# A change to a kernel

A Trainium2 kernel in Tile for eight cores. Each change is traced through the code before it is run; then its result is given, and at the end why.

## The inputs

From the reference program:

~~~python
kernel_name = 'mk_seq_postln_d1_jaxref_r8_d7400a'
~~~

The reference program's inputs, by name, type and shape, before any split over the cores:

~~~text
L0_attn_x: bfloat16 [4, 512, 128]
L0_attn_qkv_w: bfloat16 [384, 128]
L0_attn_qkv_b: bfloat16 [384]
L0_attn_fc_w: bfloat16 [128, 128]
L0_attn_fc_b: bfloat16 [128]
L0_ffn_w1_w: bfloat16 [512, 128]
L0_ffn_w1_s: bfloat16 [512]
L0_ffn_w2_w: bfloat16 [512, 128]
L0_ffn_w2_s: bfloat16 [512]
L0_ffn_h1_w: bfloat16 [512, 512]
L0_ffn_h1_s: bfloat16 [512]
L0_ffn_h2_w: bfloat16 [512, 512]
L0_ffn_h2_s: bfloat16 [512]
L0_ffn_w3_w: bfloat16 [128, 512]
L0_ffn_w3_s: bfloat16 [128]
~~~

## The kernel

This version passes the check below. Lines that stand in the diff are not repeated here, as marked.

~~~python
import contextlib
import math
import concourse.bass as bass
import concourse.tile as tile
from concourse import mybir
from concourse.libnrt import ArmIdentity
from concourse.kernels.custom_comms.operand import get_peer_info
AF = mybir.ActivationFunctionType
OP = mybir.AluOpType
AX = mybir.AxisListType
ENG = mybir.EngineType
F32 = mybir.dt.float32
BF = mybir.dt.bfloat16
SCALE = 8 ** -0.5
EPS = 1e-5
SHIFT = 70.0 / SCALE
ARMS = 128
GROW = 1.0234375
L_MIN = 1e-34
def input_shard_spec():
    batch = ("core_a", "core_b")
    spec = {"L0_attn_x": (batch, None, None)}
    for n in ("w1", "w2"):
        spec[f"L0_ffn_{n}_w"] = (batch, None)
        spec[f"L0_ffn_{n}_s"] = (batch,)
    for n in ("h1", "h2"):
        spec[f"L0_ffn_{n}_w"] = (batch, "hbm")
        spec[f"L0_ffn_{n}_s"] = (batch,)
    return spec
def _rank_addr(arm, r):
    want = arm.logical - arm.logical % 8 + r
    for k in range(ARMS):
        a = ArmIdentity(k, n=ARMS)
        if a.logical == want and a.pa.rid == arm.pa.rid:
            return a.pa
    raise ValueError(want)
def kernel(tc, ins, outs):
# ... lines 38 to 44 stand in the diff
        with contextlib.ExitStack() as spool:
            k.pss = spool.enter_context(tc.psum_pool(name="pss", bufs=2))
            with tc.manual_schedule(engines=order):
                k.start()
                k.front()
            with tc.manual_schedule(engines={ENG.Activation}):
                k.attend()
                spool.close()
                k.clear()
                with tc.collective(replica_groups=[list(range(8))], shared_outs=[k.every[:]], sems=1) as cc, \
                        tc.psum_pool(name="pst", bufs=4, reuse_waits="tile") as k.pst:
                    k.cc = cc
                    k.tail()
        o2 = out[:, :, :].rearrange("b (r p t) e -> p (b r) t e", r=2, p=128)
        nc.sync.dma_start(out=o2[:, 0], in_=k.mine[:])
        nc.sync.dma_start(out=o2[:, 1:8], in_=k.every[:, 1:8])
class _Kernel:
    def __init__(self, tc, nc, ins, cst, wrk, ps, pp):
        self.tc, self.nc, self.ins, self.cst, self.wrk, self.ps, self.pp = tc, nc, ins, cst, wrk, ps, pp
    def c(self, shape, name, dt=BF):
        return self.cst.tile(shape, dt, name=name)
    def ld(self, eng, shape, name, src):
        t = self.c(shape, name)
        eng.dma_start(out=t[:], in_=src)
        return t
    def start(self):
        nc, ins, g, v = self.nc, self.ins, self.nc.gpsimd, self.nc.vector
        self.hb = nc.tensor.partition_id() % 2
        x = ins["L0_attn_x"]
        self.xk = self.ld(nc.sync, [128, 2, 2, 128], "xk", x[0, :, :].rearrange("(h p t) d -> p h t d", h=2, p=128))
        self.wn = self.ld(nc.scalar, [96, 4, 128], "wn", ins["L0_attn_qkv_w"][:, :].rearrange("(c p) d -> p c d", p=96))
        nc.scalar.preload_act_table_set("natural_log_exp_and_others")
        col = lambda n: ins[n].rearrange("(p o) -> p o", p=128)
        self.brow0 = self.ld(nc.sync, [1, 384], "brow0", ins["L0_attn_qkv_b"].rearrange("(o e) -> o e", o=1))
        self.raw = self.c([128, 768], "raw")
        self.sraw = self.c([128, 4], "sraw")
        o = 0
        for i, n in enumerate(("w1", "w2", "h1", "h2")):
            w = ins[f"L0_ffn_{n}_w"]
            nc.sync.dma_start(out=self.raw[:, o:o + w.shape[1]], in_=w[:, :])
            o += w.shape[1]
        for i, n in enumerate(("w1", "w2", "h1", "h2")):
            nc.sync.dma_start(out=self.sraw[:, i:i + 1], in_=col(f"L0_ffn_{n}_s"))
        self.s3 = self.ld(nc.sync, [128, 1], "s3", col("L0_ffn_w3_s"))
        self.n3 = self.ld(nc.sync, [128, 512], "n3", ins["L0_ffn_w3_w"][:, :])
        self.vb = self.c([128, 1], "vb")
        nc.sync.dma_start(out=self.vb[:], in_=ins["L0_attn_qkv_b"].rearrange("(h s j) -> h j s", s=3, j=8)[:, :, 2])
        self.fcw = self.ld(nc.sync, [128, 128], "fcw", ins["L0_attn_fc_w"][:, :])
        self.fcb = self.ld(nc.sync, [128, 1], "fcb", col("L0_attn_fc_b"))
        self.zz = self.c([128, 512], "zz")
        v.memset(self.zz[:], 0.0)
        self.wTp = self.c([128, 2, 8, 32], "wTp")
        v.memset(self.wTp[:], 0.0)
        self.bpad = self.c([1, 8, 32], "bpad")
        v.memset(self.bpad[:], 0.0)
        v.memset(self.bpad[:, :, 16:18], -SHIFT)
        self.one1 = self.c([1, 128], "one1")
# ... lines 102 to 107 stand in the diff
        g.memset(hm[:], 1.0)
        spr = self.c([128, 4, 2], "spr", F32)
        g.memset(spr[:], 0.0)
        self.selN = self.c([128, 4, 32], "selN")
        g.memset(self.selN[:], 0.0)
        g.affine_select(out=ident[:], in_=ident[:], compare_op=OP.not_equal, fill=1.0, base=0,
                        pattern=[[-1, 128]], channel_multiplier=1)
        g.affine_select(out=hm[:], in_=hm[:], compare_op=OP.is_ge, fill=0.0, base=0,
                        pattern=[[-32, 4], [-8, 2]], channel_multiplier=1)
        g.affine_select(out=hm[:], in_=hm[:], compare_op=OP.is_ge, fill=0.0, base=7,
                        pattern=[[32, 4], [8, 2]], channel_multiplier=-1)
        g.affine_select(out=spr[:], in_=spr[:], compare_op=OP.not_equal, fill=1.0, base=-16,
                        pattern=[[-32, 4], [-1, 2]], channel_multiplier=1)
        g.tensor_scalar(self.selN[:, :, 16:18], hm[:], GROW, None, op0=OP.mult)
        self.tiny = self.c([128, 1], "tiny", F32)
        g.memset(self.tiny[:], 1e-30)
        self.eps = self.c([128, 1], "eps", F32)
# ... lines 125 to 130 stand in the diff
        self.nhalf = self.c([128, 1], "nhalf", F32)
# ... lines 132 to 137 stand in the diff
        g.tensor_copy(self.mk[:], hs[:].unsqueeze(2).to_broadcast([128, 8, 128]))
        self.kneg = self.c([128, 1], "kneg", F32)
        v.tensor_reduce(out=self.kneg[:], in_=spr[:].rearrange("p g j -> p (g j)"), axis=AX.X, op=OP.add, negate=True)
    def dummy(self, k, n=256):
        for _ in range(k):
            self.nc.tensor.matmul(self.dm[:, 0:n], lhsT=self.zz[:, 0:128], rhs=self.zz[:, 0:n], start=True, stop=True)
# ... lines 144 to 158 stand in the diff
        for i in range(4):
            pe.transpose(wp[i // 2][:, 96 * (i % 2):96 * (i % 2) + 96], self.wn[:, i, :], ident[0:96, 0:96])
        qp0 = ps.tile([128, 258], F32, name="qp0", tag="o")
        for i in range(2):
            pe.matmul(qp0[:, 256 + i:257 + i], lhsT=self.bpad[:, 4 * i:4 * i + 4].rearrange("o g r -> o (g r)"),
                      rhs=self.one1[:, 0:1], start=True, stop=True)
        wpv = [w[:].rearrange("d (h a s j) -> d s h a j", a=2, s=3, j=8) for w in wp]
        wto = lambda q, i: wTp[:, q, 4 * i:4 * i + 4, 0:16].rearrange("d h (a j) -> d h a j", a=2)
        v.tensor_copy(wto(1, 0), wpv[0][:, 1])
        a.copy(wto(0, 0), wpv[0][:, 0])
        v.tensor_copy(wto(1, 1), wpv[1][:, 1])
        v.tensor_copy(wto(0, 1), wpv[1][:, 0])
        bcol = self.bcol = self.c([128, 2], "bcol", F32)
        v.tensor_copy(bcol[:], qp0[:, 256:258])
        wTv = self.c([128, 128], "wTv")
        for i in range(2):
            a.copy(wTv[:, 64 * i:64 * i + 64].rearrange("d (h j) -> d h j", j=8),
                   wp[i][:].rearrange("d (h s j) -> d s h j", s=3, j=8)[:, 2])
        kT = self.kT = [self.c([128, 512], f"kT{i}") for i in range(2)]
# ... lines 178 to 184 stand in the diff
        def qfin(i, t, src, ct):
            xq = wrk.tile([128, 128], BF, name=f"xq{i}{t}", tag="xq")
            if i == 0:
                v.scalar_tensor_tensor(out=xq[:], in0=src, scalar=bcol[:, 0:1], in1=ct, op0=OP.add, op1=OP.add)
            else:
                v.tensor_tensor(xq[:], src, ct, op=OP.add)
            for hq in range(2):
                v.tensor_tensor(qm[i][t][:, hq], xq[:].unsqueeze(1).to_broadcast([128, 4, 128]),
                                self.mk[:, 4 * hq:4 * hq + 4], op=OP.mult)
        qsq = [self.c([128, 256], f"qsq{i}") for i in range(2)]
        ksq = [self.c([128, 512], f"ksq{i}") for i in range(2)]
        k2 = [self.c([128, 1], f"k2{i}", F32) for i in range(2)]
        kp = self.pss.tile([128, 2, 512], F32, name="kp", tag="s")
        projk(0, kp[:, 0])
        projq(0, qp0[:, 0:256])
        vp = self.pss.tile([128, 2, 512], F32, name="vp", tag="s")
        projk(1, vp[:, 1])
        kn = ps.tile([128, 512], F32, name="kn0", tag="m")
        for w in (slice(0, 256), slice(256, 512)):
            a.activation(ksq[0][:, w], kp[:, 0, w], AF.Square)
            pe.matmul(kn[:, w], lhsT=selN, rhs=ksq[0][:, w], start=True, stop=True)
        a.activation(qsq[0][:], qp0[:, 0:256], AF.Square, bias=bcol[:, 0:1])
        a.activation(kT[0][:], kp[:, 0], AF.Identity, bias=self.kneg[:])
        qn0 = ps.tile([128, 256], F32, name="qn0", tag="m")
        pe.matmul(qn0[:], lhsT=selN, rhs=qsq[0][:], start=True, stop=True)
        v.tensor_reduce(out=k2[0][:], in_=kn[:], axis=AX.X, op=OP.max)
        v.tensor_scalar(kT[1][:], vp[:, 1], self.kneg[:], None, op0=OP.add)
        qp1 = ps.tile([128, 256], F32, name="qp1", tag="m")
        projq(1, qp1[:])
        self.dummy(2)
        for kt in range(4):
            pe.matmul(vp[:, 0, kt * 128:(kt + 1) * 128], lhsT=xT[:, kt * 128:(kt + 1) * 128], rhs=wTv[:], start=True, stop=True)
        lq = [self.c([128, 128], f"lq{t}", F32) for t in range(2)]
        ct = [self.c([128, 128], f"ct{t}") for t in range(2)]
        for t in range(2):
            a.activation(lq[t][:], qn0[:, 128 * t:128 * t + 128], AF.Ln, bias=self.tiny[:], scale=k2[0][:])
            a.activation(ct[t][:], lq[t][:], AF.Exp, scale=0.5)
        a.copy(vaug[:, :, :, 0:8], vp[:, 0].rearrange("p (k h j) -> p k h j", k=4, j=8))
        a.activation(ksq[1][:], kT[1][:], AF.Square)
        self.consts2()
        self.dummy(2)
        self.wprep()
        qfin(0, 0, qp0[:, 0:128], ct[0][:])
        self.S(0)
        self.S(1)
        self.oinit(0)
        self.wevac()
        qs1 = self.c([128, 256], "qs1", F32)
        v.tensor_scalar(qs1[:], qp1[:], bcol[:, 1:2], None, op0=OP.add)
        v.tensor_tensor(qsq[1][:], qs1[:], qs1[:], op=OP.mult)
        kn1 = ps.tile([128, 512], F32, name="kn1", tag="m")
        pe.matmul(kn1[:], lhsT=selN, rhs=ksq[1][:], start=True, stop=True)
        qn1 = ps.tile([128, 256], F32, name="qn1", tag="m")
        pe.matmul(qn1[:], lhsT=selN, rhs=qsq[1][:], start=True, stop=True)
        v.tensor_reduce(out=k2[1][:], in_=kn1[:], axis=AX.X, op=OP.max)
        qk1 = self.c([128, 256], "qk1", F32)
        v.tensor_scalar(qk1[:], qn1[:], k2[1][:], 1e-30, op0=OP.mult, op1=OP.add)
        qfin(0, 1, qp0[:, 128:256], ct[1][:])
        self.share()
        self.attend = lambda: self._attend(locals_)
        locals_ = dict(qfin=qfin, qk1=qk1, qs1=qs1)
    def _attend(self, d):
# ... lines 247 to 304 stand in the diff
    def clear(self):
        e = self.every[:].rearrange("p r t d -> p (r t d)")
        self.nc.gpsimd.tensor_scalar(e[:, 0:512], self.allw[:, 7, 0:512], 0.0, None, op0=OP.mult)
        for w in range(1, 4):
# ... lines 309 to 323 stand in the diff
        engines = [ENG.PE, ENG.Activation, ENG.DVE, ENG.Pool]
        self.good = self.nc.values_load(self.cnt[0:1, 0:1], engines=engines, min_val=0, max_val=256)
    def redo(self):
# ... lines 327 to 346 stand in the diff
    def lnx(self, t, y, nm):
        nc, wrk = self.nc, self.wrk
        j2 = wrk.tile([128, 129], BF, name=f"xj{nm}{t}", tag="j2")
        self.rx = wrk.tile([128, 1], F32, name=f"rx{nm}{t}", tag="rs")
        nc.scalar.activation(j2[:], y[:], AF.Square, scale=128 ** -0.5, accum_out=self.rx[:])
        nc.scalar.activation(self.rx[:], self.rx[:], AF.Ln)
        nc.scalar.activation(self.rx[:], self.rx[:], AF.Exp, scale=-0.5)
    def exact(self, t):
        nc, wrk, pe, v = self.nc, self.wrk, self.nc.tensor, self.nc.vector
        o = self.o[t] = self.ps.tile([128, 512], F32, name=f"xo{t}", tag="o")
        ov = o[:, 0:144].rearrange("p (h j) -> p h j", j=9)
# ... lines 358 to 364 stand in the diff
            v.tensor_tensor(qh[:], qs[:].unsqueeze(1).to_broadcast([128, 8, 128]),
                            self.hm[:].rearrange("p g j -> p (g j)").unsqueeze(2).to_broadcast([128, 8, 128]), op=OP.mult)
            for i in range(0, 8, 2):
                nm = wrk.tile([128, 2], F32, name=f"xm{t}{st}{i}", tag="xm")
                p = wrk.tile([128, 2, 512], BF, name=f"xp{t}{st}{i}", tag="xp")
                tp = self.pst.tile([128, 2, 4, 128], BF, name=f"xt{t}{st}{i}", tag="t")
                pT = wrk.tile([128, 2, 4, 128], BF, name=f"xpT{t}{st}{i}", tag="xpT")
                for j in range(2):
                    s = self.pst.tile([128, 512], F32, name=f"xs{t}{st}{i}{j}", tag="t")
                    pe.matmul(s[:], lhsT=qh[:, i + j], rhs=self.kT[st][:], start=True, stop=True)
                    v.tensor_reduce(out=nm[:, j:j + 1], in_=s[:], axis=AX.X, op=OP.max, negate=True)
                    nc.scalar.activation(p[:, j], s[:], AF.Exp, bias=nm[:, j:j + 1])
                    for k in range(4):
                        pe.transpose(tp[:, j, k], p[:, j, 128 * k:128 * k + 128], self.ident[:])
                v.tensor_copy(pT[:], tp[:])
                for j in range(2):
                    h = 8 * st + i + j
                    for k in range(4):
                        pe.matmul(ov[:, h], lhsT=pT[:, j, k], rhs=self.vaug[:, k, h], start=(k == 0 and h == 0),
                                  stop=(k == 3), skip_group_check=True)
    def consts2(self):
        g, s = self.nc.gpsimd, self
        s.cen = s.c([128, 128], "cen")
        g.tensor_scalar(s.cen[:], s.ident[:], 1.0 / 128, None, op0=OP.subtract)
        s.cen2 = s.c([128, 128], "cen2")
        g.tensor_scalar(s.cen2[:], s.cen[:], 2.0, None, op0=OP.mult)
        s.wt = {}
        f = s.c([128, 4], "sf", F32)
        g.tensor_copy(f[:], s.sraw[:])
        s.ws = s.c([128, 768], "ws")
        for i, (lo, hi) in enumerate(((0, 128), (128, 256), (256, 512), (512, 768))):
            g.tensor_scalar(s.ws[:, lo:hi], s.raw[:, lo:hi], f[:, i:i + 1], 0.5 if i == 1 else 1.0, op0=OP.mult, op1=OP.mult)
        f3 = s.c([128, 1], "sf3", F32)
        g.tensor_copy(f3[:], s.s3[:])
        s.w3s = s.c([128, 512], "ws3")
        g.tensor_scalar(s.w3s[:], s.n3[:], f3[:], None, op0=OP.mult)
    def wprep(self):
        nc = self.nc
        p = self.ps.tile([128, 5, 128], BF, name="pw", tag="m")
        nc.tensor.transpose(p[:, 0], self.ws[:, bass.ds(self.hb * 128, 128)], self.ident[:])
        for i in range(4):
            nc.tensor.transpose(p[:, 1 + i], self.ws[:, 256 + 128 * i:384 + 128 * i], self.ident[:])
        self.myw = self.c([128, 640], "myw")
        self.pw = p
    def wevac(self):
        self.nc.vector.tensor_copy(self.myw[:], self.pw[:].rearrange("p i f -> p (i f)"))
    def share(self):
        tc = self.tc
        self.allw = self.c([128, 8, 640], "allw")
        with tc.collective(replica_groups=[list(range(8))], shared_outs=[self.allw[:]], sems=1) as cc:
            cc.remote_dma_broadcast_einops(self.allw[:], self.myw[:], remote_sem=cc.sems[0], repeat="R p f -> S p R f")
            cc.wait_inc(cc.sems[0], 16, acquire=[self.allw[:]])
    def w12(self, i, c):
        return self.allw[:, 2 * c + i, 0:128]
# ... lines 419 to 460 stand in the diff
        fp = ps.tile([128, 128], F32, name="fp", tag="m")
        nc.tensor.matmul(fp[:], lhsT=self.fcw[:], rhs=self.cen[:], start=True, stop=True)
        fcT = self.wt["fc"] = self.c([128, 128], "fcT")
        nc.vector.tensor_copy(fcT[:], fp[:])
    def bprep(self):
        nc, ps = self.nc, self.ps
        bp = ps.tile([1, 128], F32, name="bp", tag="m")
        nc.tensor.matmul(bp[:], lhsT=self.vb[:], rhs=self.wt["fc"][:], start=True, stop=False)
        nc.tensor.matmul(bp[:], lhsT=self.fcb[:], rhs=self.cen[:], start=False, stop=True)
        self.brow = self.c([1, 128], "brow")
        nc.vector.tensor_copy(self.brow[:], bp[:])
    def w3prep(self):
        nc = self.nc
        p = self.ps.tile([128, 4, 128], F32, name="p3", tag="m")
        w3 = self.w3s
        for k in range(4):
            nc.tensor.matmul(p[:, k], lhsT=w3[:, 128 * k:128 * k + 128], rhs=self.cen[:], start=True, stop=True)
# ... lines 478 to 495 stand in the diff
        tp = ps.tile([128, 128], BF, name=f"tp{t}", tag="m")
        nc.tensor.transpose(tp[:], self.on[t][:].rearrange("p h j -> p (h j)"), self.ident[:])
        self.oT[t] = wrk.tile([128, 128], BF, name=f"oT{t}", tag="oT")
        nc.vector.tensor_copy(self.oT[t][:], tp[:])
    def fc(self, t):
        self.nc.tensor.matmul(self.y[t][:, 0:128], lhsT=self.oT[t][:], rhs=self.wt["fc"][:], start=False, stop=True)
    def rstd(self, t, y, nm):
        nc, wrk = self.nc, self.wrk
        j2 = wrk.tile([128, 129], BF, name=f"j{nm}{t}", tag="j2")
        ss = wrk.tile([128, 1], F32, name=f"ss{nm}{t}", tag="ss")
# ... lines 506 to 556 stand in the diff
                    self.nc.tensor.matmul(ps[hf][:, c], lhsT=self.wh(name, k, 2 * hf + c),
                                          rhs=src[k // 2][:, k % 2], start=(k == 0 and c == 0),
# ... lines 559 to 582 stand in the diff
            r = arm.logical % 8
            if r != 0:
                pi = get_peer_info(arm.pa, _rank_addr(arm, 0))
                cc.remote_dma(every[:, r], mine[:], remote_sem=cc.sems[0], pid=pi.peer_pid,
                              routing_id=pi.peer_routing_id, dma_engine_mask=pi.peer_dma_mask)
            else:
                tot = sum(bin(get_peer_info(_rank_addr(arm, k), arm.pa).peer_dma_mask).count("1") for k in range(1, 8))
                cc.wait_entry_barrier(synchronizes=[every[:]])
                cc.wait_inc(cc.sems[0], tot, acquire=[every[:]])
~~~

## The check

Each version is built for the chip and then run in the instruction-level simulator with its race detector on. The run must end, and the outputs must be finite and agree with the reference within bounds. A version can fail by a data race, a semaphore race, a deadlock, NaN or inf, wrong values, a read of memory that it has not written, or a refusal by the build. The simulator fills memory that was never written with NaN and refuses most reads of bytes that still belong to an earlier tile. Tile gives a tile its slot at its first write; tiles of one tag take their slots in the order in which the code first writes them, while other ready work may be reordered; a deadlock over slots is found when the kernel is built. The race detector takes semaphore waits and drains, with what follows from them, as order. Queue order serves between TensorE's matmuls and transposes, except in the row-tile case below; on another engine it does not order a compute instruction's write after an earlier compute instruction's read, whatever the distance. It also counts as data races, when nothing orders them, two engines on one PSUM bank and 32-partition quadrant, reads included; two matmuls from different row tiles of one tiling mode into one bank and quadrant; and two Pool instructions in which different Q7 cores both read or both write the same 16 partitions, the cores being counted from each operand's start partition. A wait on an engine's compute instruction covers its earlier compute instructions. Most reads of SBUF or PSUM bytes last written under another tensor's name are refused, padding included.

## Change 1, to the kernel above

~~~diff
--- before.py
+++ after.py
@@ -38,7 +38,7 @@
     nc = tc.nc
     out = outs[0]
     with tc.sbuf_pool(name="cst", bufs=1) as cst, tc.sbuf_pool(name="wrk", bufs=2) as wrk, \
-            tc.sbuf_pool(name="pp", bufs=3) as pp, \
+            tc.sbuf_pool(name="pp", bufs=1) as pp, \
             tc.psum_pool(name="ps", bufs=2) as ps:
         order = {ENG.PE, ENG.Activation, ENG.DVE, ENG.Pool, ENG.SP}
         k = _Kernel(tc, nc, ins, cst, wrk, ps, pp)
@@ -102,6 +102,9 @@
         v.memset(self.one1[:], 1.0)
         self.every = self.c([128, 8, 2, 128], "every")
         self.mine = self.c([128, 2, 128], "mine")
+        self.x1T = self.c([128, 256], "x1T")
+        self.r2 = [self.c([128, 2, 256], f"r2{i}") for i in range(2)]
+        self.pt3 = [self.c([128, 1088], f"p{i}") for i in range(3)]
         self.ident = ident = self.c([128, 128], "ident")
         g.memset(ident[:], 0.0)
         hm = self.hm = self.c([128, 4, 2], "hm", F32)
@@ -125,6 +128,10 @@
         g.memset(self.eps[:], EPS)
         self.onesc = self.c([128, 1], "onesc")
         g.memset(self.onesc[:], 1.0)
+        self.lm = self.c([128, 3], "lm", F32)
+        self.onesh = self.c([128, 1], "onesh")
+        g.memset(self.onesh[:], 1.0)
+        g.memset(self.onesh[64:128], 0.0)
         self.lrow = self.c([1, 16, 9], "lrow")
         g.memset(self.lrow[:], 0.0)
         g.memset(self.lrow[:, :, 8:9], 1e-37)
@@ -132,6 +139,8 @@
         g.memset(self.nhalf[:], -0.5)
         self.vaug = self.c([128, 4, 16, 9], "vaug")
         g.memset(self.vaug[:, :, :, 8:9], 1.0)
+        for p in self.pt3:
+            g.memset(p[:, 1024:1088], 0.0)
         hs = self.c([128, 8], "hs")
         g.tensor_tensor(hs[:], hm[:].rearrange("p g j -> p (g j)"), spr[:].rearrange("p g j -> p (g j)"), op=OP.add)
         self.mk = self.c([128, 8, 128], "mk")
@@ -144,15 +153,16 @@
     def front(self):
         nc, ps, wrk, v, a, pe = self.nc, self.ps, self.wrk, self.nc.vector, self.nc.scalar, self.nc.tensor
         ident, wTp, vaug = self.ident, self.wTp, self.vaug
-        self.sp, self.pt, self.o, self.x1T, self.ab, self.on, self.y, self.oT = {}, {}, {}, {}, {}, {}, {}, {}
+        self.dmk = None
+        self.sp, self.pt, self.o, self.ab, self.on, self.y, self.oT, self.x1 = {}, {}, {}, {}, {}, {}, {}, {}
         self.dm = ps.tile([128, 512], F32, name="dm", tag="o")
         pe.matmul(self.dm[:, 0:256], lhsT=self.zz[:, 0:128], rhs=self.zz[:, bass.ds(self.hb * 256, 256)], start=True, stop=True)
         self.dummy(3)
         xp = ps.tile([128, 512], BF, name="xp", tag="m")
         for i in range(4):
             pe.transpose(xp[:, i * 128:(i + 1) * 128], self.xk[:, i // 2, i % 2, :], ident[:])
-        self.xT = xT = self.c([128, 512], "xT")
-        v.tensor_copy(xT[:], xp[:])
+        self.xT = xT = self.c([128, 576], "xT")
+        v.tensor_copy(xT[:, 0:512], xp[:])
         a.copy(self.bpad[:, :, 0:16].rearrange("o h (a j) -> o h a j", a=2),
                self.brow0[:].rearrange("o (h a s j) -> o s h a j", a=2, s=3, j=8)[:, 0])
         wp = [ps.tile([128, 192], BF, name="wp0", tag="m"), self.pss.tile([128, 192], BF, name="wp1", tag="s")]
@@ -178,7 +188,7 @@
         qm = self.qm = [[self.c([128, 2, 4, 128], f"qm{i}{t}") for t in range(2)] for i in range(2)]
         selN = self.selN[:].rearrange("p g r -> p (g r)")
         def projk(i, dst):
-            pe.matmul(dst, lhsT=wTp[:, 1, 4 * i:4 * i + 4].rearrange("d g r -> d (g r)"), rhs=xT[:], start=True, stop=True)
+            pe.matmul(dst, lhsT=wTp[:, 1, 4 * i:4 * i + 4].rearrange("d g r -> d (g r)"), rhs=xT[:, 0:512], start=True, stop=True)
         def projq(i, dst):
             pe.matmul(dst, lhsT=wTp[:, 0, 4 * i:4 * i + 4].rearrange("d g r -> d (g r)"),
                       rhs=xT[:, bass.ds(self.hb * 256, 256)], start=True, stop=True)
@@ -247,58 +257,57 @@
         ps, v, a, pe = self.ps, self.nc.vector, self.nc.scalar, self.nc.tensor
         qfin, qk1, qs1 = (d[n] for n in "qfin qk1 qs1".split())
         ct1 = self.c([128, 256], "ct1")
-        def guard_s1_ln():
+        def guard_s1():
             a.activation(qk1[:], qk1[:], AF.Ln)
-        def guard_s1_act():
             a.activation(ct1[:], qk1[:], AF.Exp, scale=0.5)
         def qfin1(t):
             return lambda: qfin(1, t, qs1[:, 128 * t:128 * t + 128], ct1[:, 128 * t:128 * t + 128])
-        acts = {2: guard_s1_ln, 3: guard_s1_act}
+        acts = {2: guard_s1}
         fill = {
-            1: [self.fcprep], 2: [self.w3prep], 3: [self.bprep], 4: [qfin1(0)], 5: [qfin1(1)], 7: [lambda: self.ypre(0)],
-            11: [lambda: self.norm(0)], 12: [lambda: self.fc(0), lambda: self.ln1(0)], 14: [lambda: self.ypre(1)],
+            2: [qfin1(0)], 3: [self.fcprep], 4: [qfin1(1)], 5: [self.bprep], 6: [self.w3prep],
+            8: [lambda: self.ypre(0)], 9: [lambda: self.norm(0), lambda: self.low(0)],
+            10: [lambda: self.onT(0)], 11: [lambda: self.fc(0), lambda: self.ln1(0), lambda: self.ypre(1), lambda: self.norm(1), lambda: self.low(1)],
+            12: [lambda: self.onT(1), lambda: self.x1t(0)], 13: [lambda: self.fc(1), lambda: self.ln1(1), lambda: self.ypre(2)],
+            14: [lambda: self.x1t(1), lambda: self.keep(2)],
         }
-        mid = {14: lambda: self.onT(0)}
         with self.tc.manual_schedule(engines={ENG.PE, ENG.Activation}):
             for n in range(16):
                 self.EX(n)
                 if n in acts:
                     acts[n]()
-                if n == 11:
-                    self.AV(n)
                 if n + 2 < 16:
-                    self.S(n + 2, mid.get(n + 2))
-                if n != 11:
-                    self.AV(n)
+                    self.S(n + 2)
+                self.AV(n)
                 for f in fill.get(n, []):
                     f()
     def tail(self):
         a = self.nc.scalar
         a.preload_act_table_set("gelu_and_others")
-        self.norm(1)
-        self.x1t(0)
-        self.onT(1)
-        self.fc(1)
-        self.keep(self.pt[15], 2)
+        self.norm(2)
+        self.onT(2)
+        self.fc(2)
+        self.low(2)
         self.l12(0)
         self.flag()
-        g0 = self.glu(0)
-        self.ln1(1)
+        def late():
+            with self.tc.high_priority():
+                self.ln1(2)
+                self.x1t(2)
+        g0 = self.glu(0, late)
         p0 = self.hl(0, "h1", g0)
-        self.x1t(1)
         self.l12(1)
+        g1 = self.glu(1)
         r0 = self.gelu(0, "h1", p0)
-        g1 = self.glu(1)
+        p1 = self.hl(1, "h1", g1)
         p0 = self.hl(0, "h2", r0)
-        r0 = self.gelu(0, "h2", p0)
-        p1 = self.hl(1, "h1", g1)
-        f0 = self.fin(0, r0)
         r1 = self.gelu(1, "h1", p1)
+        self.gelu(0, "h2", p0)
+        p1 = self.hl(1, "h2", r1)
+        f0 = self.fin(0)
+        self.gelu(1, "h2", p1)
         self.ln2(0, f0)
-        p1 = self.hl(1, "h2", r1)
-        r1 = self.gelu(1, "h2", p1)
         self.count()
-        f1 = self.fin(1, r1)
+        f1 = self.fin(1)
         self.ln2(1, f1)
         self.redo()
         self.send()
@@ -309,15 +318,11 @@
             self.nc.gpsimd.tensor_copy(e[:, 512 * w:512 * w + 512], e[:, 0:512])
     def flag(self):
         nc, wrk, ps = self.nc, self.wrk, self.ps
-        lm = wrk.tile([128, 2], F32, name="lm", tag="lm")
-        for t in range(2):
-            ov = self.o[t][:, 0:144].rearrange("p (h j) -> p h j", j=9)
-            nc.vector.tensor_reduce(out=lm[:, t:t + 1], in_=ov[:, :, 8], axis=AX.X, op=OP.min)
-        ok = wrk.tile([128, 2], BF, name="ok", tag="ok")
-        nc.vector.tensor_scalar(ok[:], lm[:], L_MIN, None, op0=OP.is_ge)
         cp = ps.tile([1, 1], F32, name="cp", tag="m")
-        for t in range(2):
-            nc.tensor.matmul(cp[:], lhsT=self.onesc[:], rhs=ok[:, t:t + 1], start=(t == 0), stop=(t == 1))
+        ok = wrk.tile([128, 3], BF, name="ok", tag="ok")
+        nc.vector.tensor_scalar(ok[:], self.lm[:], L_MIN, None, op0=OP.is_ge)
+        for t in range(3):
+            nc.tensor.matmul(cp[:], lhsT=(self.onesh if t else self.onesc)[:], rhs=ok[:, t:t + 1], start=(t == 0), stop=(t == 2))
         self.cnt = wrk.tile([1, 1], mybir.dt.int32, name="cnt", tag="cnt")
         nc.vector.tensor_copy(self.cnt[:], cp[:])
     def count(self):
@@ -327,20 +332,22 @@
         tc, nc, wrk = self.tc, self.nc, self.wrk
         mine2 = self.c([128, 2, 128], "mine2")
         with tc.If(self.good < 256):
-            for t in range(2):
+            for t in range(3):
                 self.exact(t)
                 self.norm(t)
                 self.ypre(t)
                 self.onT(t)
                 self.fc(t)
                 self.lnx(t, self.y[t], "a")
-                self.x1 = wrk.tile([128, 128], BF, name=f"xx1{t}", tag="x1")
-                nc.vector.tensor_scalar(self.x1[:], self.y[t][:, 0:128], self.rx[:], None, op0=OP.mult)
+                self.diag(t, self.rx)
+                nc.vector.tensor_copy(self.x1[t][:], self.y[t][:, 0:128])
                 self.x1t(t)
+            for t in range(2):
                 self.l12(t)
                 r = self.gelu(t, "h1", self.hl(t, "h1", self.glu(t)))
-                r = self.gelu(t, "h2", self.hl(t, "h2", r))
-                f = self.fin(t, r)
+                self.gelu(t, "h2", self.hl(t, "h2", r))
+            for t in range(2):
+                f = self.fin(t)
                 self.lnx(t, f, "b")
                 nc.vector.tensor_scalar(mine2[:, t], f[:, 0:128], self.rx[:], None, op0=OP.mult)
             nc.gpsimd.tensor_copy(self.mine[:], mine2[:])
@@ -358,7 +365,7 @@
         for st in range(2):
             qp = self.ps.tile([128, 128], F32, name=f"xqp{t}{st}", tag="m")
             pe.matmul(qp[:], lhsT=self.wTp[:, 0, 4 * st:4 * st + 4].rearrange("d g r -> d (g r)"),
-                      rhs=self.xT[:, bass.ds(self.hb * 256 + t * 128, 128)], start=True, stop=True)
+                      rhs=self.xT[:, bass.ds(self.hb * 256 + self.off[t], 128)], start=True, stop=True)
             qs = wrk.tile([128, 128], BF, name=f"xqs{t}{st}", tag="xqs")
             v.tensor_scalar(qs[:], qp[:], self.bcol[:, st:st + 1], SCALE, op0=OP.add, op1=OP.mult)
             qh = wrk.tile([128, 8, 128], BF, name=f"xqh{t}{st}", tag="xqh")
@@ -419,42 +426,50 @@
     def wh(self, name, k, c):
         o = (128 if name == "h1" else 384) + 128 * (k % 2)
         return self.allw[:, 2 * c + k // 2, o:o + 128]
-    chunks = [(t, st, hq, kp) for st in range(2) for t in range(2) for hq in range(2) for kp in range(2)]
-    def S(self, n, mid=None):
+    off = (0, 128, 192)
+    col = (slice(0, 128), slice(128, 192), slice(192, 256))
+    batch = (slice(0, 192), slice(192, 256))
+    chunks = [(0, 0, h, k) for h in (0, 1) for k in (0, 1)] + [(1, 0, 0, 0), (1, 0, 0, 1)] + \
+        [(0, 1, h, k) for h in (0, 1) for k in (0, 1)] + [(t, st, 0, k) for t, st in ((1, 1), (2, 0), (2, 1)) for k in (0, 1)]
+    def S(self, n):
         t, st, hq, kp = self.chunks[n]
-        sp = self.sp[n] = self.pss.tile([128, 2, 4, 128], F32, name=f"s{n}", tag="s")
+        sp = self.sp[n] = self.pss.tile([128, 1024], F32, name=f"s{n}", tag="s")
+        qm = self.qm[st]
         for kk in range(2):
             k0 = (2 * kp + kk) * 128
-            if kk == 1 and mid:
-                mid()
-            self.nc.tensor.matmul(sp[:, kk], lhsT=self.kT[st][:, k0:k0 + 128], rhs=self.qm[st][t][:, hq], start=True, stop=True)
+            dst = sp[:, 512 * kk:512 * kk + 512]
+            if t == 0:
+                rhs = qm[0][:, hq]
+                dst = dst.rearrange("p (h q) -> p h q", h=4)
+            else:
+                o = self.off[t] - 128
+                rhs = qm[1][:].rearrange("p a g q -> p (a g) q")[:, :, o:o + 64]
+                dst = dst.rearrange("p (h q) -> p h q", h=8)
+            self.nc.tensor.matmul(dst, lhsT=self.kT[st][:, k0:k0 + 128], rhs=rhs, start=True, stop=True)
     def EX(self, n):
-        self.pt[n] = self.pp.tile([128, 2, 4, 128], BF, name=f"p{n}", tag="p")
-        self.nc.scalar.activation(self.pt[n][:], self.sp[n][:], AF.Exp, scale=SCALE)
+        self.pt[n] = self.pt3[n % 3]
+        self.nc.scalar.activation(self.pt[n][:, 0:1024], self.sp[n][:], AF.Exp, scale=SCALE)
     def oinit(self, t):
         self.o[t] = self.ps.tile([128, 512], F32, name=f"o{t}", tag="o")
         self.nc.tensor.matmul(self.o[t][:, 0:144], lhsT=self.one1[:, 0:128], rhs=self.lrow[:].rearrange("o h j -> o (h j)"),
                               start=True, stop=False, skip_group_check=True)
-    def keep(self, src, k):
-        dm = self.ps.tile([128, 512], F32, name="dmk", tag="o")
-        w = src[:]
-        if len(w.shape) == 4:
-            w = w[:, 0].rearrange("p h q -> p (h q)")
-        else:
-            w = w.rearrange("p c q -> p (c q)")
-        n = w.shape[1]
+    def keep(self, k):
+        if self.dmk is None:
+            self.dmk = self.ps.tile([128, 512], F32, name="dmk", tag="o")
         for _ in range(k):
-            self.nc.tensor.matmul(dm[:, 0:n], lhsT=self.zz[:, 0:128], rhs=w, start=True, stop=True)
+            self.nc.tensor.matmul(self.dmk[:], lhsT=self.zz[:, 0:128], rhs=self.zz[:], start=True, stop=True)
     def AV(self, n):
         t, st, hq, kp = self.chunks[n]
         if t not in self.o:
             self.oinit(t)
         ov = self.o[t][:, 0:144].rearrange("p (h j) -> p h j", j=9)
+        nh, w = (4, 128) if t == 0 else (8, 64)
         for kk in range(2):
-            for hh in range(4):
+            for hh in range(nh):
                 h = 8 * st + 4 * hq + hh
                 kt = 2 * kp + kk
-                self.nc.tensor.matmul(ov[:, h], lhsT=self.pt[n][:, kk, hh], rhs=self.vaug[:, kt, h],
+                q0 = 512 * kk + w * hh
+                self.nc.tensor.matmul(ov[:, h], lhsT=self.pt[n][:, q0:q0 + 128], rhs=self.vaug[:, kt, h],
                                       start=False, stop=(kt == 3), skip_group_check=True)
     def fcprep(self):
         nc, ps = self.nc, self.ps
@@ -478,18 +493,21 @@
         w = self.wt["3"] = self.c([128, 4, 128], "T3")
         nc.vector.tensor_copy(w[:], p[:])
     def norm(self, t):
-        nc, wrk, ps = self.nc, self.wrk, self.ps
+        nc, wrk = self.nc, self.wrk
         ov = self.o[t][:, 0:144].rearrange("p (h j) -> p h j", j=9)
+        self.on[t] = wrk.tile([128, 16, 8], BF, name=f"on{t}", tag="on")
         rc = wrk.tile([128, 16, 1], F32, name=f"rc{t}", tag="rc")
         nc.vector.reciprocal(rc[:], ov[:, :, 8:9])
-        on = wrk.tile([128, 16, 8], BF, name=f"on{t}", tag="on")
-        nc.vector.tensor_tensor(on[:], ov[:, :, 0:8], rc[:].to_broadcast([128, 16, 8]), op=OP.mult)
-        self.on[t] = on
+        nc.vector.tensor_tensor(self.on[t][:], ov[:, :, 0:8], rc[:].to_broadcast([128, 16, 8]), op=OP.mult)
+    def low(self, t):
+        ov = self.o[t][:, 0:144].rearrange("p (h j) -> p h j", j=9)
+        self.nc.vector.tensor_reduce(out=self.lm[:, t:t + 1], in_=ov[:, :, 8], axis=AX.X, op=OP.min)
     def ypre(self, t):
         nc, ps = self.nc, self.ps
         y = self.y[t] = ps.tile([128, 129], F32, name=f"y{t}", tag="m")
         nc.vector.memset(y[:, 128:129], (128 * EPS) ** 0.5)
-        nc.tensor.matmul(y[:, 0:128], lhsT=self.xT[:, bass.ds(self.hb * 256 + t * 128, 128)], rhs=self.cen2[:], start=True, stop=False)
+        nc.tensor.matmul(y[:, 0:128], lhsT=self.xT[:, bass.ds(self.hb * 256 + self.off[t], 128)], rhs=self.cen2[:],
+                         start=True, stop=False)
         nc.tensor.matmul(y[:, 0:128], lhsT=self.one1[:, 0:128], rhs=self.brow[:], start=False, stop=False)
     def onT(self, t):
         nc, wrk, ps = self.nc, self.wrk, self.ps
@@ -506,51 +524,70 @@
         nc.scalar.activation(j2[:], y[:], AF.Square, scale=128 ** -0.5, accum_out=ss[:])
         rs = wrk.tile([128, 1], F32, name=f"rs{nm}{t}", tag="rs")
         nc.gpsimd.tensor_tensor(rs[:], ss[:], self.nhalf[:], op=OP.pow)
-        return rs
+        ys = wrk.tile([128, 128], BF, name=f"ys{nm}{t}", tag="ys")
+        nc.scalar.copy(ys[:], y[:, 0:128])
+        return rs, ys
+    def diag(self, t, rs):
+        self.x1[t] = self.wrk.tile([128, 128], BF, name=f"ys{t}", tag="ys")
+        self.dg = self.wrk.tile([128, 128], BF, name=f"dg{t}", tag="dg")
+        self.nc.vector.tensor_scalar(self.dg[:], self.ident[:], rs[:], None, op0=OP.mult)
     def ln1(self, t):
         nc, wrk = self.nc, self.wrk
-        if t == 0:
-            st = wrk.tile([128, 6], F32, name="st", tag="st")
+        if t < 2:
+            st = wrk.tile([128, 6], F32, name=f"st{t}", tag="st")
             nc.vector.bn_stats(st[:], self.y[t][:, 0:128])
-            mv = wrk.tile([128, 2], F32, name="mv", tag="mv")
+            mv = wrk.tile([128, 2], F32, name=f"mv{t}", tag="mv")
             nc.vector.bn_aggr(mv[:], st[:])
             nc.vector.tensor_scalar(mv[:, 1:2], mv[:, 1:2], EPS, None, op0=OP.add)
-            rs = wrk.tile([128, 1], F32, name="rs0", tag="rs")
+            rs = wrk.tile([128, 1], F32, name=f"rs{t}", tag="rs")
             nc.gpsimd.tensor_tensor(rs[:], mv[:, 1:2], self.nhalf[:], op=OP.pow)
+            ys = wrk.tile([128, 128], BF, name=f"ys{t}", tag="ys")
+            nc.vector.tensor_copy(ys[:], self.y[t][:, 0:128])
         else:
-            rs = self.rstd(t, self.y[t], "a")
-        self.x1 = wrk.tile([128, 128], BF, name=f"x1{t}", tag="x1")
-        nc.vector.tensor_scalar(self.x1[:], self.y[t][:, 0:128], rs[:], None, op0=OP.mult)
+            rs, ys = self.rstd(t, self.y[t], "a")
+        self.diag(t, rs)
+        self.x1[t] = ys
     def x1t(self, t):
-        nc, wrk, ps = self.nc, self.wrk, self.ps
-        tp = ps.tile([128, 128], BF, name=f"xtp{t}", tag="m")
-        nc.tensor.transpose(tp[:], self.x1[:], self.ident[:])
-        self.x1T[t] = wrk.tile([128, 128], BF, name=f"x1T{t}", tag="x1T")
-        nc.vector.tensor_copy(self.x1T[t][:], tp[:])
+        nc, ps, w = self.nc, self.ps, 64 if t else 128
+        tp = ps.tile([128, 128], F32, name=f"xtp{t}", tag="m")
+        nc.tensor.matmul(tp[:, 0:w], lhsT=self.x1[t][:], rhs=self.dg[:, 0:w], start=True, stop=True)
+        nc.vector.tensor_copy(self.x1T[:, self.col[t]], tp[:, 0:w])
     def l12(self, t):
-        a = [self.pst.tile([128, 2, 128], F32, name=f"a{t}{hf}", tag="t") for hf in range(2)]
-        b = [(self.ps if t else self.pst).tile([128, 4, 128], F32, name=f"b{t}", tag="m" if t else "t")]
-        b = [b[0][:, 0:2], b[0][:, 2:4]]
+        w = self.batch[t].stop - self.batch[t].start
+        a = [self.pst.tile([128, 2, w], F32, name=f"a{t}{hf}", tag="t") for hf in range(2)]
+        if t == 0:
+            b = [self.pst.tile([128, 2, w], F32, name=f"b{t}{hf}", tag="t") for hf in range(2)]
+            b = [x[:] for x in b]
+        else:
+            b = self.ps.tile([128, 4, w], F32, name=f"b{t}", tag="m")
+            b = [b[:, 0:2], b[:, 2:4]]
         for i, dst, hf in ((0, a[0], 0), (0, a[1], 1), (1, b[0], 0), (1, b[1], 1)):
             for c in range(2):
-                self.nc.tensor.matmul(dst[:, c], lhsT=self.w12(i, 2 * hf + c), rhs=self.x1T[t][:], start=True, stop=True)
-        self.ab[t] = a, b
-    def glu(self, t):
+                self.nc.tensor.matmul(dst[:, c], lhsT=self.w12(i, 2 * hf + c), rhs=self.x1T[:, self.batch[t]], start=True, stop=True)
+        self.ab[t] = a, b, w
+    def glu(self, t, hook=None):
         nc, wrk = self.nc, self.wrk
-        a, b = self.ab[t]
-        new = lambda n, hf, dt: wrk.tile([128, 2, 128], dt, name=f"{n}{t}{hf}", tag=f"{n}{hf}")
+        a, b, w = self.ab[t]
+        new = lambda n, hf, dt: wrk.tile([128, 2, w], dt, name=f"{n}{t}{hf}", tag=f"{n}{hf}{t}")
         th = [new("th", hf, F32) for hf in range(2)]
         u, bs, gt = ([new(n, hf, BF) for hf in range(2)] for n in ("u", "bs", "g"))
-        for hf in range(2):
+        def tanh(hf):
             nc.scalar.activation(th[hf][:], a[hf][:], AF.Tanh, scale=0.5)
-        for hf in range(2):
+        def side(hf):
             nc.scalar.copy(bs[hf][:], b[hf])
+        def prod1(hf):
             nc.vector.scalar_tensor_tensor(out=u[hf][:], in0=th[hf][:], scalar=1.0, in1=a[hf][:], op0=OP.add, op1=OP.mult)
-        for hf in range(2):
+        def prod2(hf):
             nc.vector.tensor_tensor(gt[hf][:], u[hf][:], bs[hf][:], op=OP.mult)
+        tanh(0), tanh(1), side(0)
+        if hook:
+            hook()
+        side(1)
+        prod1(0), prod1(1), prod2(0), prod2(1)
         return gt
     def hl(self, t, name, src):
-        ps = [self.pst.tile([128, 2, 128], F32, name=f"h{name}{t}{hf}", tag="t") for hf in range(2)]
+        w = self.batch[t].stop - self.batch[t].start
+        ps = [self.pst.tile([128, 2, w], F32, name=f"h{name}{t}{hf}", tag="t") for hf in range(2)]
         for ks, hf in (((0, 1), 0), ((0, 1), 1), ((2, 3), 0), ((2, 3), 1)):
             for k in ks:
                 for c in range(2):
@@ -559,24 +596,30 @@
                                           stop=(k == 3), skip_group_check=True)
         return ps
     def gelu(self, t, name, p):
+        w = self.batch[t].stop - self.batch[t].start
         rs = []
         for hf in range(2):
-            r = self.wrk.tile([128, 2, 128], BF, name=f"r{name}{t}{hf}", tag=f"r{name}{hf}")
-            self.nc.scalar.activation(r[:], p[hf][:], AF.Gelu)
-            rs.append(r)
+            if name == "h1":
+                r = self.wrk.tile([128, 2, w], BF, name=f"r{name}{t}{hf}", tag=f"r{name}{hf}{t}")
+                rs.append(r)
+                dst = r[:]
+            else:
+                dst = self.r2[hf][:, :, self.batch[t]]
+            self.nc.scalar.activation(dst, p[hf][:], AF.Gelu)
         return rs
-    def fin(self, t, src):
+    def fin(self, t):
         nc = self.nc
+        tok = slice(128 * t, 128 * t + 128)
         f = self.ps.tile([128, 129], F32, name=f"f{t}", tag="o")
         nc.vector.memset(f[:, 128:129], (128 * EPS) ** 0.5)
-        nc.tensor.matmul(f[:, 0:128], lhsT=self.x1T[t][:], rhs=self.cen[:], start=True, stop=False)
+        nc.tensor.matmul(f[:, 0:128], lhsT=self.x1T[:, tok], rhs=self.cen[:], start=True, stop=False)
         for k in range(4):
-            nc.tensor.matmul(f[:, 0:128], lhsT=src[k // 2][:, k % 2], rhs=self.wt["3"][:, k], start=False, stop=(k == 3))
+            nc.tensor.matmul(f[:, 0:128], lhsT=self.r2[k // 2][:, k % 2, tok], rhs=self.wt["3"][:, k], start=False, stop=(k == 3))
         return f
     def ln2(self, t, f):
         nc, wrk = self.nc, self.wrk
-        rs = self.rstd(t, f, "b")
-        nc.vector.tensor_scalar(self.mine[:, t], f[:, 0:128], rs[:], None, op0=OP.mult)
+        rs, fs = self.rstd(t, f, "b")
+        nc.vector.tensor_scalar(self.mine[:, t], fs[:], rs[:], None, op0=OP.mult)
     def send(self):
         tc, cc, every, mine = self.tc, self.cc, self.every, self.mine
         for arm in tc.SwitchCoreId([ENG.Pool], n=ARMS):
~~~

### Trace

1. Hunks in the diff's order.
 - Pool `pp` goes to bufs=1.
 - New constants: `x1T`, `r2`, three `pt3` buffers of 1088 columns, `lm`, `onesh`. Memsets cover `onesh` and columns 1024:1088 of each `pt3`.
 - `xT` grows from 512 to 576 columns; its copy becomes `xT[:, 0:512]`, and `projk` reads 0:512.
 - `_attend` gets a new fill table, and the tail is reordered.
 - `flag` reads `self.lm` with three columns; `redo` runs three attention tiles.
 - `exact` and `ypre` index by `off = (0, 128, 192)`.
 - `chunks`, `S`, `EX`, `AV` and `keep` are rewritten for one 128-query tile and two 64-query tiles.
 - `low` is added. `rstd` returns a copy too, and `diag` and a matmul form of `x1t` are added.
 - `l12`, `glu`, `hl` and `gelu` run at widths 192 and 64; `fin` reads `x1T` and `r2`.

2. Chunks. Numbers 0..3 are t=0 st=0, 4..5 are t=1 st=0, and 6..9 are t=0 st=1. Numbers 10..11 are t=1 st=1, 12..13 are t=2 st=0, and 14..15 are t=2 st=1. For t=0, `rhs = qm[0][:, hq]` is [128,4,128], 512 columns. For t=1, o=0, and for t=2, o=64; `qm[1]` viewed as (a g)=8 heads and sliced by 64 is also 512 columns. Each output is 2048 bytes, one bank. S(6) is issued at n=4 and needs `qm[1][0]`, written by `qfin1(0)` at n=2. S(10), at n=8, needs `qm[1][1]` from `qfin1(1)` at n=4. Both writes come earlier.

3. Does AV read past the exponentials? With w=64, q0 = 512*kk + 64*hh, whose last value is 960, so the read is 960:1088. `EX` writes 0:1024 and `g.memset(p[:, 1024:1088], 0.0)` writes the rest, under the same tensor. Rows 64..127 of `o[1]` and `o[2]` hold products of a neighbouring head's weights. They are finite and positive, with `lrow` adding 1e-37. This read is covered. EX(n) over AV(n-3) in `pt3[n % 3]` is a tracked write after read on a shared tile.

4. PSUM tag "o", two slots, outside `redo`: dm, qp0, o0, o1, o2, dmk, f0, f1.
 - o1 is first written at AV(4), after qp0's last read in `qfin(0, 1, ...)`.
 - o2 is first written at AV(12); o0's readers `norm(0)` and `low(0)` are at n=9.
 - dmk at n=14 follows `norm(1)` and `low(1)` at n=11.
 - f0 takes o2's slot after `norm(2)` and `low(2)`, or that of dmk after its last matmul.
 No cycle appears.

5. PSUM tag "m", two slots.
 - y0 (n=8) and tp0 (n=10) come first; y1 (n=11) takes tp0's slot.
 - tp1 (n=12) needs y0 free; y0's readers `bn_stats` and `tensor_copy(ys...)` are in `ln1(0)` at n=11.
 - xtp0 follows tp1, and y2 at n=13 follows xtp0.
 - xtp1 at n=14 needs y1, which is read out in `ln1(1)` at n=13.
 - tp2, cp, xtp2 and b1 follow with y2 held only until `rstd`.
 No cycle here either.

6. `pst`, four slots. `l12(0)` fills four tiles of 1536 bytes each. `hl(0, "h1")` takes two after `glu(0)`, and `l12(1)` takes two for a, with b in `ps`. `hl(1, "h1")` comes after `gelu(0, "h1")`. The order is consistent. `l12(0)` reads x1T 0:192, written by x1t(0) and x1t(1). `l12(1)` reads 192:256 after the hook's `x1t(2)`.

7. `diag` makes a tile "ys" that `ln1` replaces by `self.x1[t] = ys`. The discarded tile is never written, so it takes no slot at any first write. `self.dg` is a single attribute, but x1t(0) at n=12 precedes ln1(1) at n=13, and x1t(1) at n=14 precedes ln1(2).

8. `flag`: t=0 counts with `onesc` for 128, and t=1,2 with `onesh` for 64 each, 256 in all. This matches `self.good < 256`. All three `lm` columns are written by `low`.

9. Who writes `xT` columns 512..575? The allocation is `self.c([128, 576], "xT")`. The only write is `v.tensor_copy(xT[:, 0:512], xp[:])`. The added memsets name `onesh` and `p[:, 1024:1088]`; `zz`, `wTp` and `bpad` are other tensors. The lines left out of the listing are those inside the hunks, and none writes columns 512..575 of `xT`. `projk` reads 0:512 and `projq` at most 256:512, so neither touches the tail.

10. Who reads those columns? `ypre(t)` uses `xT[:, bass.ds(self.hb * 256 + self.off[t], 128)]`.
 - t=0: 0:128 or 256:384.
 - t=1: 128:256 or 384:512.
 - t=2, hb=0: 192:320, written.
 - t=2, hb=1: 256+192 = 448, so 448:576. Columns 512..575 were never written.
 The range is inside the 576 columns, so it is not out of bounds. `hb = partition_id() % 2` is 1 on half of the cores, and `ypre(2)` stands unconditionally in the fill of n=13. The read happens on every schedule.

11. Could the read be harmless, since rows 64..127 of tile 2 are discarded? The simulator holds NaN there, and as lhsT those columns become output partitions 64..127 of `y[2]`. `rstd` makes NaN in `ss` and `rs` on those rows and copies NaN rows into `ys`. In `x1t(2)` the product `lhsT=self.x1[t]` by `rhs=self.dg[:, 0:64]` contracts over all 128 partitions. NaN times a zero of `dg` is NaN, so the valid x1T columns 192..255 are poisoned as well. The pad does not close.

12. The other widened reads. `exact(2)` has the same 448:576 range but runs only inside the `If`. `fin` reads `r2[..., tok]` 0:128 and 128:256; batch 0 writes 0:192 and batch 1 writes 192:256, and both `gelu` h2 calls complete before `fin(1)`. `fin(0)` needs only 0:128. The reads of `fin` are covered.

13. Weighing. Slot orders, the `pt3` pad and the count close. The fault met first, and certain on odd cores, is the PE read of `xT[:, 512:576]` in `ypre(2)`, memory that nothing wrote. NaN in the output is its consequence and the nearest alternative label. The forecast is a failure as a read of never-written memory.

Verdict before the run: it reads memory that it has not written, or goes out of bounds (chance of passing: 4 in 100).

### Result

The version read memory that it had not written, or went out of bounds.

~~~text
concourse.bass_interp.WorkerFailure: Worker process crashed during simulation: 2 (exit code 1), 4 (exit code 1), 6 (exit code 1), 8 (exit code 1)
Worker 2 raised RuntimeError: Attempt to read data for sbuf tensor xT_210 (id: 43) accessed memory that's partially uninitialized
(The other workers' errors are in this exception's `raised`, and on stderr.)
~~~

## Trying a fix

Steps 9 and 10 found this. The message's `xT_210` is the 576-column `xT`; at `hb` = 1, `ypre(2)` reads 448:576, of which 512:576 is unwritten. Zeros beside the allocation also cover the same slice in `exact(2)`. Ids 2, 4, 6, 8 match four odd ranks.

~~~diff
--- before.py
+++ after.py
@@ -163,4 +163,5 @@
             pe.transpose(xp[:, i * 128:(i + 1) * 128], self.xk[:, i // 2, i % 2, :], ident[:])
         self.xT = xT = self.c([128, 576], "xT")
+        v.memset(xT[:, 512:576], 0.0)
         v.tensor_copy(xT[:, 0:512], xp[:])
         a.copy(self.bpad[:, :, 0:16].rearrange("o h (a j) -> o h a j", a=2),
~~~

With 512:576 zeroed, both readers of 448:576 find finite data. The extra rows of `y[2]` stay finite, and zeros in `dg[:, 0:64]` remove them. No space is added and the Vector write touches no column of the copy. The main remaining risk is a race hidden so far. Chance of passing: 70 in 100.

The patched version passed the check.

The run confirms that zeros in columns 512:576 of `xT` let the kernel pass in the simulator; the patched version was not run on a chip. The patch cures the fault and gives up nothing of the change. No race was reported for the two `onesh` memsets that the forecast feared. The run does not show whether `exact(2)`, inside `tc.If`, was executed, so its read rests on the code.

## Why change 1 failed

The deciding rule, from the check, is that most reads of never-written memory are refused, even where the result would be discarded. Before the change `ypre` started at `self.hb * 256 + t * 128` with t at most 1, so its reads ended at column 512 at the latest, the end of both the tile and its copy.

On a chip the bytes would be stale. Finite garbage that overflows nowhere would drop out, while NaN or inf patterns would spoil the kept columns, so harm is possible but not certain (not run).

The trace in hindsight. The forecast of the trace was right, and steps 9 and 10 decided it; recounted, both hold. Step 3 says that the rows are "finite and positive". Only column 8 of each head, the sum of weights over the ones of `vaug` plus 1e-37, is positive; columns 0..7 carry values of either sign. The coverage finding there stands. Step 5 says that y0 and tp0 "come first" under tag "m"; `fp` (n=3), `bp` (n=5) and `p3` (n=6) take slots of that tag before them, as do the tiles of `front`. All of these are read out without waiting for a later tile that takes their slot, so no cycle follows. Step 11 calls the entries of `dg` zeros on the NaN rows; `diag` multiplies `ident` by `rs`, so with NaN in `rs` those rows of `dg` are NaN too, and the kept columns would be poisoned all the same. That spread was not run: the simulator stopped at the read. The pass of the patched version bears out the slot orders of steps 4 to 6 and the `pt3` pad in the simulator. It does not settle the count of 256, since a short count would only send the kernel through `redo`; that count rests on the code. The trace does not weigh the two Pool memsets of `onesh`, whose writes overlap from different Q7 cores; the passing run reported no race there.

To carry over. When a tile is cut to fewer valid rows but its operand is still loaded at full width, compute the last offset plus the full width for every value that the core-dependent offset can take, and find the writer of each padding column that was added to make room.
